# A change to a kernel

A Trainium2 kernel in raw Bass. Each change is traced through the code before it is run; then its result is given, and at the end why.

## The inputs

The reference program's inputs, by name, type and shape:

~~~text
x: float32 [1, 2048, 256]
ctx_768: float32 [1, 1601, 192]
mask_BxS2_bf1: bool [1, 1601]
L0_xattn_g_norm: float32 [256]
L0_xattn_null_kv: float32 [2, 64]
L0_xattn_Wq: float32 [256, 1024]
L0_xattn_Wkv: float32 [192, 2048]
L0_xattn_Wout: float32 [1024, 256]
L0_xattn_g_out: float32 [256]
L0_ffn_k0: bool [512, 1024]
L0_ffn_k1: bool [1024, 1024]
L0_ffn_k2: bool [1024, 256]
L0_ffn_s0: float32 []
L0_ffn_s1: float32 []
L0_ffn_s2: float32 []
~~~

## The kernel

This version passes the check below. Parts that the changes do not touch are left out, as marked.

~~~python
from contextlib import ExitStack
import concourse.bass as bass
from concourse import mybir
F32 = mybir.dt.float32
F32R = mybir.dt.float32r
U8 = mybir.dt.uint8
ALU = mybir.AluOpType
ACT = mybir.ActivationFunctionType
AX = mybir.AxisListType
P = 128
SEQ, DIM = 2048, 256
CTX, CDIM = 1601, 192
HEADS, HD = 16, 64
INNER = HEADS * HD
PAIRS = HEADS // 2
QT = SEQ // P
QB, QW = 4, 512
DC = DIM // P
KEYS = CTX + 1
KT = (KEYS + P - 1) // P
# ... lines 21 to 24 left out
KCH = KPAD // 4
MXW = 402
MXH = 2 * MXW
FF = 1024
FK = FF // P
EPS = 1e-5
SCALE = float(HD) ** -0.5
MASKED = -30000.0
STEPS = QB * KT
RING = 4
CREDIT = 4
assert STEPS % RING == 0 and 4 * MXW >= KEYS and 4 * MXW <= KPAD and KPAD % 4 == 0
L_STEPS = {qb: KT * (qb + 1) + 2 for qb in range(QB - 1)}
def plan_side(first, last):
    plan = {s: [] for s in range(STEPS + 1)}
    if not first:
        plan[2].append(("LP", QB - 1))
    for qb, s in L_STEPS.items():
# ... lines 43 to 48 stand in the diff
            plan[4 + c].append(("Q", c))
        busy = [x for s in L_STEPS.values() for x in (s, s + 1)]
        steps = [s for s in range(SA_FIRST, SA_LAST + 1) if s not in busy]
        halves = 4 * QT
        for i, s in enumerate(steps):
            for j in range(i * halves // len(steps), (i + 1) * halves // len(steps)):
                plan[s].append(("SA", j // (2 * QT), j % (2 * QT) // 2, j % 2))
        plan[31].append(("MX", 0))
        plan[50].append(("MX", 1))
    n = 0
    out = {}
    for s in range(STEPS + 1):
        out[s] = []
        for job in plan[s]:
            out[s].append((n, job))
            n += 1
    return out, n
def plan_head():
    values = iter([("V", h, part) for h in range(2 * KT) for part in range(2)])
    order = [("CT", i) for i in range(CT_N)] + [("K", c) for c in range(4)]
    order += [next(values) for _ in range(V_FIRST)]
    def queries(c):
        return [("XT", 2 * c), next(values), ("XT", 2 * c + 1), next(values), ("Q", c), next(values)]
    order += queries(0) + queries(1)
    n = 0
    for c in range(4):
        for g in range(2):
            for qt in range(4 * c, 4 * c + 4):
                for half in range(2):
                    if (c, g, qt, half) == (3, 1, 13, 1):
                        order.append(("MX", 0))
                    order.append(("SA", g, qt, half))
                    n += 1
                    if n % 7 in (0, 2, 4, 6):
                        order += [job for job in (next(values, None),) if job]
        if c + 2 < 4:
            order += queries(c + 2)
    order.append(("MX", 1))
    assert not list(values)
    out, n = [], 0
    for job in order:
        if job[0] in ("CT", "XT", "V"):
            out.append((None, job))
        else:
            out.append((n, job))
            n += 1
    return out, n
CT_N = (KT + 1) // 2
# ... lines 97 to 105 stand in the diff
assert SIDE_N % 2 == 0 and TOTAL_N % 2 == 0
def gpsimd_sums(g, s, last):
    if g == 0:
        return True
    return s % 3 == 0 if last else SA_FIRST <= s <= SA_LAST + 2 and s % 2 == 0
def plan_chain():
    roots, steps = [], []
    for k in range(8):
        if k < 4:
            roots.append(("A", k))
            steps.append(("A1", k))
        if 1 <= k < 5:
            roots.append(("B", k - 1))
            steps += [("B1", k - 1), ("B2", k - 1), ("B3", k - 1), ("B4", k - 1)]
        if 2 <= k < 6:
            steps.append(("C1", k - 2))
    return {r: n for n, r in enumerate(roots)}, {s: n + 1 for n, s in enumerate(steps)}
SQ, ORDER = plan_chain()
CHAIN_N = len(ORDER)
# ... lines 125 to 132 left out
def xattn_ffn_kernel(nc, x, ctx_in, mask, g_norm, null_kv, wq, wkv, wout, g_out, k0, k1, k2, s0, s1, s2, out):
    v_dram = nc.dram_tensor("v_scratch", [PAIRS, P, KT, P], F32, kind="Internal").ap()
    o_dram = nc.dram_tensor("o_scratch", [PAIRS, P, SEQ], F32, kind="Internal").ap()
    with ExitStack() as es:
        def psum(name, shape):
            return es.enter_context(nc.psum_tensor(name, shape, F32))
        def sem(name):
            return es.enter_context(nc.semaphore(name))
        start = (nc.sbuf_base + 63) // 64 * 64
        at = {"": start}
        def sb(name, shape, dt=F32, region=""):
            size = 1
            for n in shape[1:]:
                size *= n
            size = (size * (1 if dt == U8 else 4) + 63) // 64 * 64
            t = nc.alloc_sbuf_tensor_at(name, shape, dt, offset=at[region])
            at[region] += size
            return t
# ... lines 151 to 156 stand in the diff
        scol = sb("scol", [P, 3])
        s2x8 = sb("s2x8", [P, 1])
        mxh = sb("mxh", [P, 2, QT, 2])
        mx = sb("mx", [P, 2, QT])
        rowbuf = [sb(f"rowbuf{g}", [QT, P], F32R) for g in range(2)]
        wqp = [sb(f"wqp{u}", [P, DC, P]) for u in range(2)]
# ... lines 163 to 165 left out
        def operands(u):
            for g in range(2):
                qdup[u].append(sb(f"qdup{u}{g}", [P, SEQ], F32R))
                qrest[u].append(sb(f"qrest{u}{g}", [P, SEQ], F32R))
                khl[u].append(sb(f"khl{u}{g}", [P, KPAD], F32R))
                krest[u].append(sb(f"krest{u}{g}", [P, KPAD], F32R))
        at["tail0"] = at[""]
        operands(0)
        at["w02"] = at[""]
        xT = sb("xT", [P, DC, SEQ])
        at["head"] = at["tail1"] = at[""]
        operands(1)
# ... lines 178 to 183 stand in the diff
        oraw = [sb(f"oraw{r}", [P, QW]) for r in range(2)]
        rec = [sb(f"rec{r}", [P, QW]) for r in range(2)]
        onorm = [sb(f"onorm{r}", [P, QW]) for r in range(2)]
        end_all = at[""]
        assert end_all <= nc.sbuf_usable_end, end_all
        xs = sb("xs", [P, QT, DIM], region="head")
# ... lines 190 to 195 left out
        grow = sb("grow", [DC, P], region="head")
# ... lines 197 to 201 left out
        assert at["head"] <= end_operands1
        wo_sb = sb("wo_sb", [P, PAIRS, DIM], region="tail0")
        k0raw = sb("k0raw", [P, 2 * DC, FF], U8, region="tail0")
        k1raw = sb("k1raw", [P, FK, FF], U8, region="tail0")
        k2raw = sb("k2raw", [P, FK, DIM], U8, region="tail0")
        otb = sb("otb", [P, PAIRS, QW], region="tail0")
        xres = sb("xres", [P, QT, DIM], region="tail0")
        gout = sb("gout", [P, DIM], region="tail0")
        at["small"] = at["tail0"]
        end_operands0 = at["w02"]
        w0 = sb("w0", [P, DC, FF], F32R, region="w02")
        w2 = sb("w2", [P, FK, DIM], F32R, region="w02")
        assert at["w02"] <= at["tail1"]
        ysb = [sb(f"ysb{r}", [P, DIM], region="tail1") for r in range(2)]
        w1 = sb("w1", [P, FK, FF], F32R, region="tail1")
        yhi = sb("yhi", [P, DC, QW], F32R, region="tail1")
        ylo = sb("ylo", [P, DC, QW], F32R, region="tail1")
        h0hi = sb("h0hi", [P, FK, QW], F32R, region="tail1")
        h0lo = sb("h0lo", [P, FK, QW], F32R, region="tail1")
        h1hi = sb("h1hi", [P, FK, QW], F32R, region="tail1")
        h1lo = sb("h1lo", [P, FK, QW], F32R, region="tail1")
        hf = [sb(f"hf{r}", [P, QW], region="tail1") for r in range(2)]
        fT = [sb(f"fT{m}", [P, QW], region="tail1") for m in range(DC)]
        attn = [sb(f"attn{r}", [P, DIM], region="small") for r in range(2)]
        obuf = [sb(f"obuf{r}", [P, DIM], region="tail1") for r in range(2)]
        cst = [sb(f"cst{r}", [P, 2, 6], region="small") for r in range(2)]
# ... lines 228 to 233 stand in the diff
        ps_o = [psum(f"ps_o{r}", [P, 512]) for r in range(2)]
# ... lines 235 to 241 stand in the diff
        ld_gn, gT_made, gcol_made = sem("ld_gn"), sem("gT_made"), sem("gcol_made")
        ident_made = sem("ident_made")
        clear_ctx = sem("clear_ctx")
# ... lines 245 to 252 left out
        side_made = [sem(f"side_made{r}") for r in range(2)]
        side_free = [sem(f"side_free{r}") for r in range(2)]
# ... lines 255 to 262 left out
        pv_done = sem("pv_done")
        sum_done = [sem(f"sum_done{g}") for g in range(2)]
        o_copied = sem("o_copied")
        rec_made = sem("rec_made")
# ... lines 267 to 273 stand in the diff
        h_made, h_free = sem("h_made"), sem("h_free")
        split_step = sem("split_step")
        cv_made, csd_made = sem("cv_made"), sem("csd_made")
        cstep = sem("cstep")
        stood = sem("stood")
        y_made, yhi_made, y_split = sem("y_made"), sem("yhi_made"), sem("y_split")
# ... lines 280 to 283 left out
        def slot_of(j, pair):
            if pair is None:
                return j % 2, j // 2
            if isinstance(pair[0], int) and pair[0] == 0:
                j += HEAD_N
                return j % 2, j // 2
            j += BEFORE_1
            return j % 2, j // 2 + (pair[0] - 1) * (SIDE_N // 2)
        FIRST_PAIR, LAST_PAIR = (0, 0, 0), (PAIRS - 1, (PAIRS - 1) // 2, (PAIRS - 1) % 2)
        def after(pair):
            if pair is None:
# ... lines 295 to 297 left out
        def pair_loop(eng, body):
            body(FIRST_PAIR, PLAN_FIRST, True, False)
            with eng.Fori(0, PAIRS // 2 - 1) as it:
                body((2 * it + 1, it, 1), PLAN, False, False)
                body((2 * it + 2, it + 1, 0), PLAN, False, False)
            body(LAST_PAIR, PLAN_LAST, False, True)
        def turns_before(b):
            return 0 if isinstance(b, int) and b == 0 else 8 * b - 4
        def add_tile(eng, n, s, g):
            qb, kt = s // KT, s % KT
            a = acc[g][qb % 2][:, :]
            eng.wait_ge(p_made[g], 1 + STEPS * n + s + 1)
# ... lines 310 to 316 stand in the diff
            eng.dma_start(wkp0[u][:, :], wkv[0:P, bass.ds(c, P)]).then_inc(w_loaded[u], 16)
            eng.dma_start(wkp1[u][0:CDIM - P, :], wkv[P:CDIM, bass.ds(c, P)]).then_inc(w_loaded[u], 16)
        @block.sync
        def _(sp):
# ... lines 321 to 358 left out
            for _, job in HEAD:
# ... lines 360 to 365 left out
                elif job == ("K", 3):
                    copy_k(0, 0)
                elif job[0] == "Q":
                    copy_q(0, 0, slice(job[1] * QW, (job[1] + 1) * QW), job[1] + 1, q0_copied[job[1]])
                elif job == ("MX", 0):
                    sp.wait_ge(init, 11)
                    set_shift(0, 0, 0)
                elif job[0] == "MX":
                    set_shift(0, 0, 1)
            def load_ot(b):
                sp.dma_start(otb[:, :, :], o_dram[:, :, bass.ds(b * QW, QW)].rearrange("k p q -> p k q")).then_inc(ot_loaded, 16)
            def body(pair, plan, first, last):
# ... lines 378 to 382 left out
                if not last:
# ... lines 384 to 387 left out
                    if not first:
                        store_o(n - 1, QB - 1)
                        sp.wait_ge(pv_done, CREDIT + STEPS * n)
                    sp.dma_start(vp[nu][:, :, :], v_dram[nn]).then_inc(v_loaded, 16)
                    copy_q(nn, nu, slice(0, SEQ), 4, q_copied)
                else:
                    store_o(n - 1, QB - 1)
                    sp.wait_ge(pv_done, CREDIT + STEPS * n)
                    sp.dma_start(k0raw[:, :, :], k0.rearrange("(c p) n -> p c n", p=P)).then_inc(ld_raw, 16)
                    sp.dma_start(k2raw[:, :, :], k2.rearrange("(c p) n -> p c n", p=P)).then_inc(ld_raw, 16)
                    sp.dma_start(k1raw[:, :, :], k1.rearrange("(c p) n -> p c n", p=P)).then_inc(ld_raw, 16)
                    sp.dma_start(wo_sb[:, :, :], wout.rearrange("(c p) n -> p c n", p=P)).then_inc(ld_tail, 16)
                    sp.dma_start(xres[:, :, :], x[0].rearrange("(t p) d -> p t d", p=P)).then_inc(ld_tail, 16)
                    sp.dma_start(gout[:, :], g_out.unsqueeze(0).broadcast_to([P, DIM])).then_inc(ld_tail, 16)
# ... lines 402 to 407 left out
                if last:
                    sp.wait_ge(o_stored[0], 16 * 2 * PAIRS)
# ... lines 410 to 415 left out
            pair_loop(sp, body)
            def store_out(b):
                for t in range(4):
# ... lines 419 to 430 stand in the diff
            store_out(QB - 1)
            for r in range(2):
                sp.wait_ge(out_stored[r], 16 * (1 + 2 * QB))
        @block.gpsimd
        def _(gp):
            gp.memset(ctxA[:, NULL_TILE, :], 0.0).then_inc(clear_ctx, 1)
            gp.memset(mask8[:, :], 0).then_inc(clear_ctx, 1)
            gp.memset(ident[:, :], 0.0).then_inc(ident_made, 1)
            gp.wait_ge(ident_made, 1)
            gp.affine_select(out=ident[:, :], in_=ident[:, :], compare_op=ALU.not_equal, fill=1.0, base=0,
# ... lines 441 to 444 left out
            gp.wait_ge(clear_ctx, 2)
            gp.memset(wv1[CDIM - P:C1, :], 0.0).then_inc(init, 1)
            for u in range(2):
# ... lines 448 to 453 stand in the diff
            gp.affine_select(out=ctxA[:, NULL_TILE, CDIM + 1:CAUG], in_=ctxA[:, NULL_TILE, CDIM + 1:CAUG],
                             compare_op=ALU.not_equal, fill=1.0, base=-NULL_ROW, pattern=[[0, 1]],
                             channel_multiplier=1).then_inc(null_set, 1)
# ... lines 457 to 476 left out
            def body(pair, plan, first, last):
                n, half, u = pair
                def normalise(n, qb):
                    gp.wait_ge(rec_made, 4 * n + qb + 1)
                    gp.wait_ge(o_copied, 2 + 4 * n + qb + 1)
                    gp.wait_ge(o_stored[qb % 2], 16 * (1 + 2 * n + qb // 2))
                    gp.tensor_tensor(onorm[qb % 2][:, :], oraw[qb % 2][:, :], rec[qb % 2][:, :],
                                     ALU.mult).then_inc(norm_done, 1)
                for s in range(STEPS):
                    for g in range(2):
                        if s % KT and gpsimd_sums(g, s, last):
                            add_tile(gp, n, s, g)
                    if s == L_STEPS[0] - KT + 2 and not first:
                        normalise(n - 1, QB - 1)
# ... lines 491 to 496 stand in the diff
            gp.sem_inc(o_stored[0], 16)
            gp.sem_inc(o_stored[1], 16)
            gp.sem_inc(sum_done[0], CREDIT)
# ... lines 500 to 507 stand in the diff
            act.sem_inc(p_made[0], 1)
            act.sem_inc(p_made[1], 1)
            act.sem_inc(f_free, 3)
            def wait_side(j, pair):
                slot, before = slot_of(j, pair)
                act.wait_ge(side_made[slot], before + 1)
                return slot
            def side(j, job, pair):
                nxt, _, nu = after(pair)
                if job[0] == "K":
                    if job[1] == 0 and pair is not None:
# ... lines 519 to 521 left out
                    slot = wait_side(j, pair)
                    cols = slice(job[1] * KCH, (job[1] + 1) * KCH)
                    for g in range(2):
                        act.activation(khl[nu][g][hi_rows(g), cols], ps_side[slot][hi_rows(g), 0, 0:KCH],
                                       ACT.Copy).then_inc(k_hi, 1)
                elif job[0] == "Q":
                    slot = wait_side(j, pair)
                    cols = slice(job[1] * QW, (job[1] + 1) * QW)
                    for g in range(2):
                        act.activation(qdup[nu][g][hi_rows(g), cols], ps_side[slot][hi_rows(g), 0, :],
                                       ACT.Copy).then_inc(q_hi, 1)
                elif job[0] == "MX":
                    slot = wait_side(j, pair)
                    g = job[1]
                    act.wait_ge(shift_set, 32 * nxt)
                    act.activation(rowbuf[g][:, :], ps_side[slot][0:QT, 0, 0:P], ACT.Copy,
                                   scale=-1.0).then_inc(row_made[g], 1)
                    act.wait_ge(row_made[g], nxt + 1)
                    act.sem_inc(side_free[slot], 1)
            def evac_v(h):
# ... lines 542 to 545 left out
                act.activation(vsb[kt % 2][:, half * 512:(half + 1) * 512], ps_o[h % 2][:, :],
                               ACT.Copy).then_inc(vh_free, 1)
            roots = iter(range(4))
            def root():
                c = next(roots)
                act.wait_ge(ln_var, c + 1)
                act.activation(sd[:, 4 * c:4 * c + 4], mv[:, 4 * c:4 * c + 4, 1], ACT.Sqrt, scale=1.0 + EPS,
                               bias=eps2col[:, :]).then_inc(ln_sd, 1)
            act.wait_ge(init, 5)
            for n, job in HEAD:
                if job[0] == "CT":
# ... lines 557 to 560 left out
                    act.activation(cT0[:, cols], ps_s[i % 2][:, 0:tiles * P], ACT.Copy)
                    act.activation(cT1[:, cols], ps_s[i % 2][0:C1, 2 * P:(2 + tiles) * P], ACT.Copy).then_inc(tr_free, 1)
                    if i >= CT_N - 2:
                        root()
                elif job[0] == "XT":
# ... lines 566 to 568 left out
                    for c in range(DC):
                        copied = act.activation(xT[:, c, t * P:(t + 2) * P], ps_s[i % 2][:, c * 2 * P:(c + 1) * 2 * P],
                                                ACT.Copy, scale=gcol[:, c:c + 1])
                    copied.then_inc(tr_free, 1)
                elif job[0] == "V":
# ... lines 574 to 581 left out
            def body(pair, plan, first, last):
                n, half, u = pair
                def copy_o(n, qb):
                    act.wait_ge(pv_done, CREDIT + STEPS * n + KT * (qb + 1))
                    act.wait_ge(norm_done, 4 * n + qb + 1)
                    act.activation(oraw[qb % 2][:, :], ps_o[qb % 2][:, :], ACT.Copy).then_inc(o_copied, 1)
                for s in range(STEPS):
                    kt = s % KT
                    freed = consumed(s - RING) + CREDIT if s >= RING else consumed(STEPS + s - RING) + CREDIT - (KT - 1) * QB
                    for g in range(2):
                        act.wait_ge(s_made[g], STEPS * n + s + 1)
                        act.wait_ge(pv_done, STEPS * n + s + 1)
                        act.wait_ge(sum_done[g], (KT - 1) * QB * n + freed)
                        act.activation(prob[g][s % RING][:, :], ps_s[g][:, :], ACT.Exp,
                                       bias=keybias[:, kt:kt + 1], scale=SCALE).then_inc(p_made[g], 1)
                    for j, job in plan[s]:
# ... lines 598 to 600 left out
                    if s == 0 and not first:
                        copy_o(n - 1, QB - 1)
                if last:
# ... lines 604 to 627 stand in the diff
                act.wait_ge(h_free, 16 * b + j + 1)
                act.activation(hf[j % 2][:, :], ps_f[j % 3], ACT.Relu, scale=scale).then_inc(h_made, 1)
                act.wait_ge(h_made, 16 * b + j + 1)
                act.sem_inc(f_free, 1)
            def tail(b, with_next):
                for m in range(8):
                    relu(b, m, scol[:, 0:1])
                for m in range(8):
                    if with_next:
                        chain(b + 1, m)
                    relu(b, 8 + m, scol[:, 1:2])
                for m in range(DC):
                    j = 16 + m
                    act.wait_ge(f_made, 18 * b + j + 1)
                    act.activation(fT[m][:, :], ps_f[j % 3], ACT.Copy, scale=s2x8[:, :]).then_inc(fT_made, 1)
                    act.wait_ge(fT_made, DC * b + m + 1)
                    act.sem_inc(f_free, 1)
            act.wait_ge(ld_g, 48)
            act.wait_ge(s2_made, 1)
# ... lines 647 to 650 left out
        def _(dve):
            dve.sem_inc(sum_done[1], CREDIT)
            dve.sem_inc(c_free, 2)
            dve.sem_inc(out_stored[0], 16)
            dve.sem_inc(out_stored[1], 16)
            dve.sem_inc(t_free, 2)
            dve.sem_inc(h_free, 2)
# ... lines 658 to 663 left out
            dve.tensor_scalar(ctxA[:, :, CDIM], m13[:, :], -1.0, 1.0, ALU.mult, ALU.add).then_inc(flag_made, 1)
            dve.tensor_tensor(keybias[:, :], m13[:, :], ctxA[:, :, CDIM + 1], ALU.add).then_inc(keybias_made, 1)
            dve.wait_ge(keybias_made, 1)
            dve.tensor_scalar(keybias[:, :], keybias[:, :], -1.0, -MASKED, ALU.add, ALU.mult).then_inc(keybias_made, 1)
            dve.wait_ge(gT_made, 1)
            dve.tensor_copy(gcol[:, :], ps_o[1][:, 0:DC]).then_inc(gcol_made, 1)
            dve.wait_ge(ld_ctx, 32)
            for i in range(CT_N):
                for kt in range(2 * i, min(2 * i + 2, KT)):
                    masked = dve.tensor_scalar(ctxA[:, kt, 0:CDIM], ctxA[:, kt, 0:CDIM], m13[:, kt:kt + 1], None, ALU.mult)
                masked.then_inc(ctx_masked, 1)
            def statistics(c):
                dve.wait_ge(ld_x[c], 16)
                for t in range(4 * c, 4 * c + 4):
                    dve.bn_stats(st[:, t, :], xs[:, t, :]).then_inc(ln_stats, 1)
                dve.wait_ge(ln_stats, 4 * (c + 1))
                for t in range(4 * c, 4 * c + 4):
                    got = dve.bn_aggr(mv[:, t, :], st[:, t, :])
                got.then_inc(ln_var, 1)
            def normalise(c):
# ... lines 684 to 687 left out
                for t in range(4 * c, 4 * c + 4):
                    dve.tensor_scalar(xs[:, t, :], xs[:, t, :], mv[:, t, 0:1], rs[:, t:t + 1],
                                      ALU.subtract, ALU.mult).then_inc(ln_out, 1)
            def side(j, job, pair):
                nxt, _, nu = after(pair)
                slot, before = slot_of(j, pair)
                if job[0] in "KQ":
                    c = job[1]
                    if job[0] == "K":
                        w, hi, whole, rest, lo_done = KCH, khl, k_hi, khl, k_lo
                    else:
                        w, hi, whole, rest, lo_done = QW, qdup, q_hi, qrest, q_lo
                    cols = slice(c * w, (c + 1) * w)
                    for g in range(2):
                        dve.wait_ge(whole, 8 * nxt + 2 * c + g + 1)
                        rows = lo_rows(g) if job[0] == "K" else hi_rows(g)
                        last = dve.tensor_tensor(rest[nu][g][rows, cols], ps_side[slot][hi_rows(g), 0, 0:w],
                                                 hi[nu][g][hi_rows(g), cols].bitcast(F32), ALU.subtract)
                        last.then_inc(lo_done, 1)
                    dve.wait_ge(lo_done, 8 * nxt + 2 * c + 2)
                    dve.sem_inc(side_free[slot], 1)
                elif job[0] == "SA":
                    _, g, qt, half = job
                    dve.wait_ge(side_made[slot], before + 1)
                    dve.reduce_max(mxh[:, g, qt, half:half + 1], ps_side[slot][:, :, 0:MXW], AX.XY).then_inc(side_free[slot], 1)
# ... lines 713 to 718 stand in the diff
                    dve.wait_ge(side_made[slot], before + 1)
                    dve.wait_ge(norm_done, block + 1)
                    dve.reciprocal(rec[qb % 2][:, :], ps_side[slot][:, 0, :]).then_inc(rec_made, 1)
                    dve.wait_ge(rec_made, block + 1)
                    dve.sem_inc(side_free[slot], 1)
# ... lines 724 to 727 left out
            beside_k = {0: lambda: statistics(2), 1: lambda: statistics(3), 2: lambda: normalise(2), 3: lambda: normalise(3)}
            for j, job in HEAD:
                if j is not None:
# ... lines 731 to 736 stand in the diff
                    for j, job in plan[s]:
# ... lines 738 to 743 stand in the diff
                        dve.tensor_tensor(w0[:, :, :], k0raw[:, 0:DC, :], k0raw[:, DC:2 * DC, :], ALU.subtract).then_inc(w_small_made, 1)
                        dve.tensor_scalar(w2[:, :, :], k2raw[:, :, :], 2.0, -1.0, ALU.mult, ALU.add).then_inc(w_small_made, 1)
# ... lines 746 to 768 stand in the diff
                    dve.sem_inc(stood, 1)
                    step(dve.bn_stats(cst[i % 2][:, 1, :], xr), ("B4", i))
                    dve.sem_inc(stood, 1)
# ... lines 772 to 778 stand in the diff
                        dve.wait_ge(t_made, turns_before(b) + i - 1)
# ... lines 780 to 797 stand in the diff
                dve.tensor_copy(hi[:, j % 8, :], hf[j % 2][:, :]).then_inc(split_step, 1)
                dve.wait_ge(split_step, 16 * b + j + 1)
# ... lines 800 to 811 stand in the diff
                    xr = xres[:, bass.ds(4 * b + t, 1), :].rearrange("p a d -> p (a d)")
# ... lines 813 to 818 stand in the diff
        @block.tensor
        def _(pe):
            pe.sem_inc(pv_done, CREDIT)
            pe.wait_ge(maskf_made, 1)
            pe.wait_ge(ident_made, 2)
            pe.transpose(ps_o[0][:, 0:KT], maskf[:, :], ident[0:KT, 0:KT]).then_inc(maskT_made, 1)
            pe.wait_ge(ld_gn, 16)
            pe.transpose(ps_o[1][:, 0:DC], grow[:, :], ident[0:DC, 0:DC]).then_inc(gT_made, 1)
# ... lines 827 to 840 left out
            def side(j, job, pair):
                nxt, nhalf, nu = after(pair)
                slot, before = slot_of(j, pair)
                if not (pair is None and before == 0):
                    pe.wait_ge(side_free[slot], before)
                ps = ps_side[slot]
                if job[0] == "K":
# ... lines 848 to 850 left out
                    pe.matmul(ps[:, 0, 0:KCH], wkp0[nu][:, :], cT0[:, cols], start=True, stop=False)
                    pe.matmul(ps[:, 0, 0:KCH], wkp1[nu][:, :], cT1[:, cols], start=False, stop=True).then_inc(side_made[slot], 1)
                elif job[0] == "Q":
                    if pair is None:
                        pe.wait_ge(tr_free, CT_N + 2 * job[1] + 2)
                    cols = slice(job[1] * QW, (job[1] + 1) * QW)
                    for c in range(DC):
                        last = pe.matmul(ps[:, 0, :], wqp[nu][:, c, :], xT[:, c, cols], start=(c == 0), stop=(c == DC - 1))
                    last.then_inc(side_made[slot], 1)
                elif job[0] == "SA":
                    _, g, qt, half = job
                    if pair is None and qt % 4 == 0 and half == 0:
                        pe.wait_ge(q0_copied[qt // 4], 32)
                    elif (g, qt, half) == (0, 0, 0):
                        pe.wait_ge(q_copied, 32 * nxt)
                    if (g, qt, half) == (0, 0, 0):
                        pe.wait_ge(k_lo, 8 * (nxt + 1))
                    for j in range(2):
# ... lines 869 to 874 stand in the diff
                    pe.wait_ge(mx_made, 2 * nxt + g + 1)
                    pe.transpose(ps[0:QT, 0, 0:P], mx[:, g, :], ident[:, :]).then_inc(side_made[slot], 1)
                else:
                    qb = job[1]
                    block = QB * (pair[0] - 1 if job[0] == "LP" else pair[0]) + qb
                    for g in range(2):
                        pe.wait_ge(sum_done[g], CREDIT + (KT - 1) * (block + 1))
                        last = pe.matmul(ps[g * HD:(g + 1) * HD, 0, :], ones[:, :], acc[g][qb % 2][:, :], start=True, stop=True)
                    last.then_inc(side_made[slot], 1)
            for n, job in HEAD:
                if job[0] == "CT":
# ... lines 886 to 891 left out
                    for k in range(min(2, KT - 2 * i)):
                        pe.transpose(ps_s[i % 2][:, k * P:(k + 1) * P], ctxA[:, 2 * i + k, 0:P], ident[:, :])
                        last = pe.transpose(ps_s[i % 2][0:C1, (2 + k) * P:(3 + k) * P], ctxA[:, 2 * i + k, P:CAUG], ident[:, :])
# ... lines 895 to 898 left out
                elif job[0] == "XT":
# ... lines 900 to 904 left out
                    for c in range(DC):
                        for k in range(2):
                            last = pe.transpose(ps_s[i % 2][:, (2 * c + k) * P:(2 * c + k + 1) * P],
                                                xs[:, t + k, c * P:(c + 1) * P], ident[:, :])
                    last.then_inc(tr_made, 1)
                elif job[0] == "V":
# ... lines 911 to 914 left out
            def values(n, u, s):
                qb, kt = s // KT, s % KT
                if kt == 0:
                    pe.wait_ge(o_copied, 4 * n + qb + 1)
                for g in range(2):
                    pe.wait_ge(p_made[g], 1 + STEPS * n + s + 1)
                    last = pe.matmul(ps_o[qb % 2][hi_rows(g), :], vp[u][:, kt, hi_rows(g)], prob[g][s % RING][:, :],
                                     start=(kt == 0), stop=(kt == KT - 1))
                last.then_inc(pv_done, 1)
            def body(pair, plan, first, last):
# ... lines 925 to 932 left out
                for s in range(STEPS):
                    qb, kt = s // KT, s % KT
                    qs, ks = slice(qb * QW, (qb + 1) * QW), slice(kt * P, (kt + 1) * P)
                    for g in range(2):
                        pe.wait_ge(p_made[g], 1 + STEPS * n + s)
# ... lines 938 to 940 left out
                    for j, job in plan[s]:
                        side(j, job, pair)
                    if s:
                        values(n, u, s - 1)
                    elif not first:
                        values(n - 1, 1 - u, STEPS - 1)
                    if s == 0:
                        pe.wait_ge(v_loaded, 16 * (n + 1))
# ... lines 949 to 1012 stand in the diff
_INS = ["x", "ctx_768", "mask_BxS2_bf1", "L0_xattn_g_norm", "L0_xattn_null_kv", "L0_xattn_Wq", "L0_xattn_Wkv",
        "L0_xattn_Wout", "L0_xattn_g_out", "L0_ffn_k0", "L0_ffn_k1", "L0_ffn_k2", "L0_ffn_s0", "L0_ffn_s1", "L0_ffn_s2"]
def kernel(**inputs):
# ... lines 1016 to 1020 left out
    for name in _INS:
# ... lines 1022 to 1025 left out
        args.append(nc.dram_tensor(f"in_{name}", a.shape, mybir.dt.from_np(a.dtype), kind="ExternalInput").ap())
    out = nc.dram_tensor("out", (1, SEQ, DIM), F32, kind="ExternalOutput").ap()
# ... lines 1028 to 1030 left out
~~~

## The check

Each version is built for the chip and then run in the instruction-level simulator with its race detector on. The run must end, and the outputs must be finite and agree with the reference within bounds. A version can fail by a data race, a semaphore race, a deadlock, NaN or inf, wrong values, a read of memory that it has not written, or a refusal by the build. The simulator fills memory that was never written with NaN and refuses most reads of bytes that still belong to an earlier tile. The race detector takes semaphore waits and drains, with what follows from them, as order. Queue order serves between TensorE's matmuls and transposes, except in the row-tile case below; on another engine it does not order a compute instruction's write after an earlier compute instruction's read, whatever the distance. It also counts as data races, when nothing orders them, two engines on one PSUM bank and 32-partition quadrant, reads included; two matmuls from different row tiles of one tiling mode into one bank and quadrant; and two Pool instructions in which different Q7 cores both read or both write the same 16 partitions, the cores being counted from each operand's start partition. A wait on an engine's compute instruction covers its earlier compute instructions. Most reads of SBUF or PSUM bytes last written under another tensor's name are refused, padding included.

## Change 1, to the kernel above

~~~diff
--- before.py
+++ after.py
@@ -43,6 +43,8 @@
         plan[s].append(("L", qb))
     if last:
         plan[STEPS].append(("L", QB - 1))
+        plan[C_STEP].append(("C", 0))
+        plan[C_STEP + 2].append(("C", 1))
     else:
         for c in range(4):
             plan[c].append(("K", c))
@@ -97,9 +99,11 @@
 XT_N = QT // 2
 V_FIRST = 7
 SA_FIRST, SA_LAST = 10, 47
+C_STEP = 30
 PLAN_FIRST, FIRST_N = plan_side(True, False)
 PLAN, SIDE_N = plan_side(False, False)
 PLAN_LAST, LAST_N = plan_side(False, True)
+C_JOBS = [n for jobs in PLAN_LAST.values() for n, job in jobs if job[0] == "C"]
 HEAD, HEAD_N = plan_head()
 BEFORE_1 = HEAD_N + FIRST_N
 TOTAL_N = BEFORE_1 + (PAIRS - 2) * SIDE_N + LAST_N
@@ -151,6 +155,7 @@
         ident = sb("ident", [P, P])
         ones = sb("ones", [P, HD])
         epscol = sb("epscol", [P, 1])
+        minus_half = sb("minus_half", [P, 4])
         eps2col = sb("eps2col", [P, 1])
         keybias = sb("keybias", [P, KT])
         gcol = sb("gcol", [P, DC])
@@ -178,6 +183,7 @@
         end_operands1 = at[""]
         cT0 = sb("cT0", [P, KPAD])
         cT1 = sb("cT1", [C1, KPAD])
+        at["vp0"] = at[""]
         vp = [sb(f"vp{u}", [P, KT, P]) for u in range(2)]
         prob = [[sb(f"prob{g}{r}", [P, QW]) for r in range(RING)] for g in range(2)]
         acc = [[sb(f"acc{g}{r}", [P, QW]) for r in range(2)] for g in range(2)]
@@ -228,6 +234,11 @@
         cmv = [sb(f"cmv{r}", [P, 2, 2], region="small") for r in range(2)]
         csd = [sb(f"csd{r}", [P, 2], region="small") for r in range(2)]
         crs = [sb(f"crs{r}", [P, 2], region="small") for r in range(2)]
+        y0 = sb("y0", [P, 4, DIM], region="vp0")
+        y0st = sb("y0st", [P, 4, 6], region="vp0")
+        y0mv = [sb(f"y0mv{r}", [P, 4, 2], region="vp0") for r in range(2)]
+        y0var = [sb(f"y0var{r}", [P, 4], region="vp0") for r in range(2)]
+        y0rs = [sb(f"y0rs{r}", [P, 4], region="vp0") for r in range(2)]
         assert at["tail1"] <= end_all, (at["tail1"], end_all)
         assert at["small"] <= end_operands0, (at["small"], end_operands0)
         ps_s = [psum(f"ps_s{g}", [P, 512]) for g in range(2)]
@@ -235,7 +246,7 @@
         ps_side = [psum(f"ps_side{r}", [P, 2, 512]) for r in range(2)]
         ps_c = ps_s
         ps_t = ps_o
-        ps_f = [ps_side[0][:, 0, :], ps_side[0][:, 1, :], ps_side[1][:, 0, :]]
+        ps_f = [ps_side[0][:, 0, :], ps_side[0][:, 1, :], ps_side[1][:, 1, :]]
         ld_ctx, ld_mask, ld_x, ld_g = sem("ld_ctx"), sem("ld_mask"), [sem(f"ld_x{c}") for c in range(4)], sem("ld_g")
         ld_wv, ld_null = sem("ld_wv"), sem("ld_null")
         init = sem("init")
@@ -267,7 +278,9 @@
         norm_done = sem("norm_done")
         o_stored = [sem(f"o_stored{r}") for r in range(2)]
         ld_tail, ld_raw, ot_loaded = sem("ld_tail"), sem("ld_raw"), sem("ot_loaded")
-        s2_made, w_small_made, w1_made = sem("s2_made"), sem("w_small_made"), [sem("w1_made_act"), sem("w1_made_gpsimd")]
+        s2_made, w_small_made, w1_made = sem("s2_made"), sem("w_small_made"), sem("w1_made")
+        y0_stats, y0_var, y0_root = sem("y0_stats"), sem("y0_var"), sem("y0_root")
+        y0_step, y0_made, half_made = sem("y0_step"), sem("y0_made"), sem("half_made")
         c_made, c_free = sem("c_made"), sem("c_free")
         t_made, t_free = sem("t_made"), sem("t_free")
         f_made, f_free = sem("f_made"), sem("f_free")
@@ -310,7 +323,6 @@
             eng.wait_ge(sum_done[g], CREDIT + (KT - 1) * (QB * n + qb) + kt - 1)
             so_far = prob[g][(s - 1) % RING][:, :] if kt == 1 else a
             eng.tensor_tensor(a, so_far, prob[g][s % RING][:, :], ALU.add).then_inc(sum_done[g], 1)
-        W1_ACT = 3
         def load_pair_weights(eng, n, u):
             c = n * P
             eng.dma_start(wqp[u][:, :, :], wq[:, bass.ds(c, P)].rearrange("(c p) n -> p c n", p=P)).then_inc(w_loaded[u], 16)
@@ -419,12 +431,12 @@
                     sp.wait_ge(res_made, 4 * b + t + 1)
                     sp.dma_start(out[0, bass.ds(b * QW + t * P, P), :], obuf[t % 2][:, :]).then_inc(out_stored[t % 2], 16)
             sp.wait_ge(o_stored[1], 16 * 2 * PAIRS)
-            sp.wait_ge(c_made, 4)
+            sp.wait_ge(y0_var, 2)
             load_ot(1)
             for r in range(2):
                 sp.wait_ge(o_stored[r], 16 * (1 + 2 * PAIRS))
             with sp.Fori(0, QB - 2) as b:
-                sp.wait_ge(c_made, 4 * b + 8)
+                sp.wait_ge(c_made, 4 * b + 4)
                 load_ot(b + 2)
                 store_out(b)
             store_out(QB - 2)
@@ -448,6 +460,7 @@
                 gp.memset(wkp1[u][CDIM - P:C1, :], 0.0).then_inc(init, 1)
             gp.wait_ge(init, 4)
             gp.memset(epscol[:, :], EPS)
+            gp.memset(minus_half[:, :], -0.5).then_inc(half_made, 1)
             gp.memset(eps2col[:, :], EPS * EPS).then_inc(init, 1)
             gp.memset(ctxA[:, 0:NULL_TILE, CDIM + 1:CAUG], 0.0).then_inc(null_set, 1)
             gp.wait_ge(clear_ctx, 1)
@@ -491,6 +504,13 @@
                     for qb, step in L_STEPS.items():
                         if s == step + 2:
                             normalise(n, qb)
+                    if last and s in (C_STEP + 4, C_STEP + 8):
+                        r = (s - C_STEP - 4) // 4
+                        gp.wait_ge(half_made, 1)
+                        gp.wait_ge(y0_var, 2 + r)
+                        gp.tensor_scalar(y0var[r][:, :], y0mv[r][:, :, 1], EPS, None, ALU.add).then_inc(y0_root, 1)
+                        gp.wait_ge(y0_root, 2 * r + 1)
+                        gp.tensor_tensor(y0rs[r][:, :], y0var[r][:, :], minus_half[:, :], ALU.pow).then_inc(y0_root, 1)
                 if last:
                     normalise(n, QB - 1)
             gp.sem_inc(norm_done, 2)
@@ -500,8 +520,8 @@
             pair_loop(gp, body)
             gp.wait_ge(ld_raw, 48)
             gp.wait_ge(pv_done, CREDIT + STEPS * PAIRS)
-            for k in range(W1_ACT, FK):
-                gp.tensor_scalar(w1[:, k, :], k1raw[:, k, :], 2.0, -1.0, ALU.mult, ALU.add).then_inc(w1_made[1], 1)
+            for k in range(FK):
+                gp.tensor_scalar(w1[:, k, :], k1raw[:, k, :], 2.0, -1.0, ALU.mult, ALU.add).then_inc(w1_made, 1)
         @block.scalar
         def _(act):
             act.sem_inc(o_copied, 2)
@@ -604,24 +624,20 @@
                     copy_o(n, QB - 1)
             act.wait_ge(keybias_made, 2)
             pair_loop(act, body)
-            act.wait_ge(ld_raw, 48)
-            act.wait_ge(pv_done, CREDIT + STEPS * PAIRS)
-            for k in range(W1_ACT):
-                act.activation(w1[:, k, :], k1raw[:, k, :], ACT.Copy, scale=2.0, bias=-1.0).then_inc(w1_made[0], 1)
             def sqrt(i, r, n):
                 act.wait_ge(cv_made, n + 1)
                 act.activation(csd[i % 2][:, r:r + 1], cmv[i % 2][:, r, 1:2], ACT.Sqrt, bias=epscol[:, :]).then_inc(csd_made, 1)
             def chain(b, k):
                 if k < 4:
-                    sqrt(k, 0, 8 * b + SQ[("A", k)])
+                    sqrt(k, 0, 8 * (b - 1) + SQ[("A", k)])
                 if 1 <= k < 5:
-                    sqrt(k - 1, 1, 8 * b + SQ[("B", k - 1)])
+                    sqrt(k - 1, 1, 8 * (b - 1) + SQ[("B", k - 1)])
                 if 4 <= k < 8:
                     t = k - 4
                     act.wait_ge(t_made, turns_before(b) + t + 1)
                     act.activation(yhi[:, :, t * P:(t + 1) * P], ps_t[t % 2][:, 0:DIM].rearrange("p (c q) -> p c q", c=DC),
                                    ACT.Copy).then_inc(yhi_made, 1)
-            for k in range(8):
+            for k in range(4, 8):
                 chain(0, k)
             def relu(b, j, scale):
                 act.wait_ge(f_made, 18 * b + j + 1)
@@ -713,6 +729,15 @@
                     if (qt, half) == (QT - 1, 1):
                         dve.wait_ge(side_free[slot], before + 1)
                         dve.reduce_max(mx[:, g, :], mxh[:, g, :, :], AX.X).then_inc(mx_made, 1)
+                elif job[0] == "C":
+                    dve.wait_ge(side_made[slot], before + 1)
+                    dve.wait_ge(pv_done, CREDIT + STEPS * (PAIRS - 1))
+                    for t in range(2 * job[1], 2 * job[1] + 2):
+                        dve.bn_stats(y0st[:, t, :], ps_side[slot][:, t % 2, 0:DIM]).then_inc(y0_stats, 1)
+                    dve.wait_ge(y0_stats, 2 * job[1] + 2)
+                    for t in range(2 * job[1], 2 * job[1] + 2):
+                        got = dve.bn_aggr(y0mv[0][:, t, :], y0st[:, t, :])
+                    got.then_inc(y0_var, 1)
                 elif job[0] in ("L", "LP"):
                     qb = job[1]
                     block = 4 * (pair[0] - 1 if job[0] == "LP" else pair[0]) + qb
@@ -731,6 +756,29 @@
                     side(j, job, None)
                     if job[0] == "K":
                         beside_k[job[1]]()
+            def attn_block_0():
+                dve.wait_ge(y0_root, 2)
+                dve.wait_ge(ld_tail, 48)
+                for i in range(2):
+                    slot, before = slot_of(C_JOBS[i], LAST_PAIR)
+                    for t in range(2 * i, 2 * i + 2):
+                        dve.tensor_scalar(y0[:, t, :], ps_side[slot][:, t % 2, 0:DIM], y0mv[0][:, t, 0:1], y0rs[0][:, t:t + 1],
+                                          ALU.subtract, ALU.mult).then_inc(y0_step, 1)
+                for i in range(2):
+                    slot, before = slot_of(C_JOBS[i], LAST_PAIR)
+                    dve.wait_ge(y0_step, 2 * i + 2)
+                    dve.sem_inc(side_free[slot], 1)
+                for t in range(4):
+                    dve.tensor_tensor(y0[:, t, :], y0[:, t, :], gout[:, :], ALU.mult).then_inc(y0_step, 1)
+                dve.wait_ge(y0_step, 8)
+                dve.tensor_tensor(xres[:, 0:4, :], xres[:, 0:4, :], y0[:, :, :], ALU.add).then_inc(y0_step, 1)
+                dve.wait_ge(y0_step, 9)
+                for t in range(4):
+                    dve.bn_stats(y0st[:, t, :], xres[:, t, :]).then_inc(y0_stats, 1)
+                dve.wait_ge(y0_stats, 8)
+                for t in range(4):
+                    got = dve.bn_aggr(y0mv[1][:, t, :], y0st[:, t, :])
+                got.then_inc(y0_var, 1)
             def body(pair, plan, first, last):
                 n, half, u = pair
                 for s in range(STEPS):
@@ -738,6 +786,13 @@
                         side(j, job, pair)
                     if s % KT and not gpsimd_sums(1, s, last):
                         add_tile(dve, n, s, 1)
+                    if last and s == C_STEP + 4:
+                        attn_block_0()
+                    if last and s == C_STEP + 8:
+                        dve.wait_ge(y0_root, 4)
+                        for t in range(4):
+                            dve.tensor_scalar(y0[:, t, :], xres[:, t, :], y0mv[1][:, t, 0:1], y0rs[1][:, t:t + 1],
+                                              ALU.subtract, ALU.mult).then_inc(y0_made, 1)
                     if last and s == 20:
                         dve.wait_ge(ld_raw, 48)
                         dve.wait_ge(ld_g, 48)
@@ -746,23 +801,23 @@
                         dve.tensor_scalar(s2x8[:, :], scol[:, 2:3], 8.0, None, ALU.mult).then_inc(s2_made, 1)
             pair_loop(dve, body)
             def chain(b, k):
-                base = CHAIN_N * b
+                base = CHAIN_N * (b - 1)
                 def step(instruction, key):
                     instruction.then_inc(cstep, 1)
                     dve.wait_ge(cstep, base + ORDER[key])
                 if k < 4:
                     i = k
-                    dve.wait_ge(c_made, 4 * b + i + 1)
+                    dve.wait_ge(c_made, 4 * (b - 1) + i + 1)
                     step(dve.bn_stats(cst[i % 2][:, 0, :], ps_c[i % 2][:, 0:DIM]), ("A1", i))
                     dve.sem_inc(stood, 1)
                     dve.bn_aggr(cmv[i % 2][:, 0, :], cst[i % 2][:, 0, :]).then_inc(cv_made, 1)
                 if 1 <= k < 5:
                     i = k - 1
-                    dve.wait_ge(csd_made, 8 * b + SQ[("A", i)] + 1)
+                    dve.wait_ge(csd_made, 8 * (b - 1) + SQ[("A", i)] + 1)
                     step(dve.reciprocal(crs[i % 2][:, 0:1], csd[i % 2][:, 0:1]), ("B1", i))
                     dve.tensor_scalar(attn[i % 2][:, :], ps_c[i % 2][:, 0:DIM], cmv[i % 2][:, 0, 0:1], crs[i % 2][:, 0:1],
                                       ALU.subtract, ALU.mult).then_inc(c_free, 1)
-                    dve.wait_ge(c_free, 2 + 4 * b + i + 1)
+                    dve.wait_ge(c_free, 2 + 4 * (b - 1) + i + 1)
                     step(dve.tensor_tensor(attn[i % 2][:, :], attn[i % 2][:, :], gout[:, :], ALU.mult), ("B2", i))
                     xr = xres[:, bass.ds(4 * b + i, 1), :].rearrange("p a d -> p (a d)")
                     step(dve.tensor_tensor(xr, xr, attn[i % 2][:, :], ALU.add), ("B3", i))
@@ -772,7 +827,7 @@
                     dve.bn_aggr(cmv[i % 2][:, 1, :], cst[i % 2][:, 1, :]).then_inc(cv_made, 1)
                 if 2 <= k < 6:
                     i = k - 2
-                    dve.wait_ge(csd_made, 8 * b + SQ[("B", i)] + 1)
+                    dve.wait_ge(csd_made, 8 * (b - 1) + SQ[("B", i)] + 1)
                     step(dve.reciprocal(crs[i % 2][:, 1:2], csd[i % 2][:, 1:2]), ("C1", i))
                     xr = xres[:, bass.ds(4 * b + i, 1), :].rearrange("p a d -> p (a d)")
                     if i >= 2:
@@ -780,18 +835,17 @@
                     dve.tensor_scalar(ysb[i % 2][:, :], xr, cmv[i % 2][:, 1, 0:1], crs[i % 2][:, 1:2],
                                       ALU.subtract, ALU.mult).then_inc(y_made, 1)
                 if 4 <= k < 8:
-                    t = k - 4
-                    dve.wait_ge(yhi_made, 4 * b + t + 1)
-                    dve.tensor_tensor(ylo[:, :, t * P:(t + 1) * P], ps_t[t % 2][:, 0:DIM].rearrange("p (c q) -> p c q", c=DC),
-                                      yhi[:, :, t * P:(t + 1) * P].bitcast(F32), ALU.subtract).then_inc(y_split, 1)
-                    dve.wait_ge(y_split, 4 * b + t + 1)
-                    dve.sem_inc(t_free, 1)
+                    rest_of_y(b, k - 4)
+            def rest_of_y(b, t):
+                dve.wait_ge(yhi_made, 4 * b + t + 1)
+                dve.tensor_tensor(ylo[:, :, t * P:(t + 1) * P], ps_t[t % 2][:, 0:DIM].rearrange("p (c q) -> p c q", c=DC),
+                                  yhi[:, :, t * P:(t + 1) * P].bitcast(F32), ALU.subtract).then_inc(y_split, 1)
+                dve.wait_ge(y_split, 4 * b + t + 1)
+                dve.sem_inc(t_free, 1)
             dve.wait_ge(pv_done, CREDIT + STEPS * PAIRS)
-            dve.wait_ge(ld_tail, 48)
-            chain(0, 0)
+            for i in range(4):
+                rest_of_y(0, i)
             side(*PLAN_LAST[STEPS][0], LAST_PAIR)
-            for k in range(1, 8):
-                chain(0, k)
             def split(b, j):
                 hi, lo = (h0hi, h0lo) if j < 8 else (h1hi, h1lo)
                 dve.wait_ge(h_made, 16 * b + j + 1)
@@ -800,12 +854,15 @@
                 dve.tensor_tensor(lo[:, j % 8, :], hf[j % 2][:, :], hi[:, j % 8, :].bitcast(F32),
                                   ALU.subtract).then_inc(h_free, 1)
             def tail(b, with_next):
-                for j in range(8):
+                for j in range(2, 8):
                     split(b, j)
                 for j in range(8):
                     if with_next:
                         chain(b + 1, j)
                     split(b, 8 + j)
+                if with_next:
+                    for j in range(2):
+                        split(b + 1, j)
                 for t in range(4):
                     dve.wait_ge(t_made, 8 * b + (8 if with_next else 4) + t + 1)
                     dve.wait_ge(out_stored[t % 2], 16 * (1 + 2 * b + t // 2))
@@ -813,6 +870,8 @@
                     dve.tensor_tensor(obuf[t % 2][:, :], ps_t[t % 2][:, 0:DIM], xr, ALU.add).then_inc(res_made, 1)
                     dve.wait_ge(res_made, 4 * b + t + 1)
                     dve.sem_inc(t_free, 1)
+            for j in range(2):
+                split(0, j)
             with dve.Fori(0, QB - 1) as b:
                 tail(b, True)
             tail(QB - 1, False)
@@ -869,6 +928,15 @@
                         cols = slice(half * MXH + j * MXW, half * MXH + (j + 1) * MXW)
                         last = pe.matmul(ps[:, j, 0:MXW], qdup[nu][g][:, qt * P:(qt + 1) * P], khl[nu][g][:, cols],
                                          start=True, stop=True)
+                    last.then_inc(side_made[slot], 1)
+                elif job[0] == "C":
+                    if job[1] == 0:
+                        pe.wait_ge(ot_loaded, 16)
+                        pe.wait_ge(ld_tail, 48)
+                    for t in range(2 * job[1], 2 * job[1] + 2):
+                        for k in range(PAIRS):
+                            last = pe.matmul(ps[:, t % 2, 0:DIM], otb[:, k, t * P:(t + 1) * P], wo_sb[:, k, :],
+                                             start=(k == 0), stop=(k == PAIRS - 1))
                     last.then_inc(side_made[slot], 1)
                 elif job[0] == "MX":
                     g = job[1]
@@ -949,64 +1017,67 @@
                 if last:
                     values(n, u, STEPS - 1)
             pair_loop(pe, body)
-            pe.wait_ge(ld_tail, 48)
             def project_out(b, t):
                 if t == 0:
                     pe.wait_ge(ot_loaded, 16 * (b + 1))
-                pe.wait_ge(c_free, 4 * b + t + 1)
+                pe.wait_ge(c_free, 4 * (b - 1) + t + 1)
                 for k in range(PAIRS):
                     last = pe.matmul(ps_c[t % 2][:, 0:DIM], otb[:, k, t * P:(t + 1) * P], wo_sb[:, k, :],
                                      start=(k == 0), stop=(k == PAIRS - 1))
                 last.then_inc(c_made, 1)
-            def turn_y(b, t):
-                pe.wait_ge(y_made, 4 * b + t + 1)
+            def turn_y(b, t, tile):
                 pe.wait_ge(t_free, turns_before(b) + t + 1)
                 for c in range(DC):
-                    last = pe.transpose(ps_t[t % 2][:, c * P:(c + 1) * P], ysb[t % 2][:, c * P:(c + 1) * P], ident[:, :])
+                    last = pe.transpose(ps_t[t % 2][:, c * P:(c + 1) * P], tile[:, c * P:(c + 1) * P], ident[:, :])
                 last.then_inc(t_made, 1)
             def chain(b, k):
                 if k < 4:
                     project_out(b, k)
                 else:
-                    turn_y(b, k - 4)
-            chain(0, 0)
+                    t = k - 4
+                    pe.wait_ge(y_made, 4 * (b - 1) + t + 1)
+                    turn_y(b, t, ysb[t % 2])
             side(*PLAN_LAST[STEPS][0], LAST_PAIR)
-            for k in range(1, 4):
-                chain(0, k)
-            pe.wait_ge(o_copied, 2 + 4 * PAIRS)
-            for k in range(4, 8):
-                chain(0, k)
-            for r in range(2):
-                pe.wait_ge(side_free[r], TOTAL_N // 2)
+            pe.wait_ge(y0_made, 4)
+            for t in range(4):
+                if t < 2:
+                    pe.wait_ge(o_copied, 2 + 4 * PAIRS - 1 + t)
+                turn_y(0, t, y0[:, t, :])
+            pe.wait_ge(side_free[0], TOTAL_N // 2)
+            pe.wait_ge(side_free[1], TOTAL_N // 2 - 1)
             pe.wait_ge(w_small_made, 2)
-            def layer(b, j, weights, m, hi, lo, depth):
+            def layer(b, j, weights, m, hi, lo, depth, inputs_split=None):
                 pe.wait_ge(f_free, 18 * b + j + 1)
                 for k in range(depth):
+                    if inputs_split is not None:
+                        pe.wait_ge(h_free, 2 + inputs_split + k + 1)
                     for part in (hi, lo):
                         last = pe.matmul(ps_f[j % 3], weights[:, k, m * P:(m + 1) * P], part[:, k, :],
                                          start=(k == 0 and part is hi), stop=(k == depth - 1 and part is lo))
                 last.then_inc(f_made, 1)
+            def first_tiles(b):
+                pe.wait_ge(y_split, 4 * b + 4)
+                for m in range(2):
+                    layer(b, m, w0, m, yhi, ylo, DC)
             def tail(b, with_next):
-                pe.wait_ge(y_split, 4 * b + 4)
-                for m in range(8):
+                for m in range(2, 8):
                     layer(b, m, w0, m, yhi, ylo, DC)
-                pe.wait_ge(w1_made[0], W1_ACT)
-                pe.wait_ge(w1_made[1], FK - W1_ACT)
+                pe.wait_ge(w1_made, FK)
                 for m in range(8):
                     if with_next:
                         chain(b + 1, m)
-                    if m == 0:
-                        pe.wait_ge(h_free, 2 + 16 * b + 8)
-                    layer(b, 8 + m, w1, m, h0hi, h0lo, FK)
-                pe.wait_ge(h_free, 2 + 16 * b + 16)
+                    layer(b, 8 + m, w1, m, h0hi, h0lo, FK, 16 * b if m == 0 else None)
                 for m in range(DC):
-                    layer(b, 16 + m, w2, m, h1hi, h1lo, FK)
+                    layer(b, 16 + m, w2, m, h1hi, h1lo, FK, 16 * b + 8 if m == 0 else None)
+                if with_next:
+                    first_tiles(b + 1)
                 pe.wait_ge(fT_made, DC * (b + 1))
                 for t in range(4):
                     pe.wait_ge(t_free, 8 * b + (8 if with_next else 4) + t + 1)
                     for c in range(DC):
                         last = pe.transpose(ps_t[t % 2][:, c * P:(c + 1) * P], fT[c][:, t * P:(t + 1) * P], ident[:, :])
                     last.then_inc(t_made, 1)
+            first_tiles(0)
             with pe.Fori(0, QB - 1) as b:
                 tail(b, True)
             tail(QB - 1, False)
~~~

### Trace

1. Hunks in order.
 - Plan: two "C" jobs in the last pair, at steps 30 and 32. `C_STEP`, `C_JOBS` added.
 - SBUF: `minus_half`; region "vp0" with `y0`, `y0st`, `y0mv`, `y0var`, `y0rs` laid over `vp[0]`.
 - PSUM: `ps_f[2]` moves to bank 1 of `ps_side[1]`.
 - Semaphores: `w1_made` becomes one; `y0_*` and `half_made` are added.
 - SP: `load_ot(1)` gated on `y0_var`; `c_made` count lowered by 4.
 - Pool: pow-based root for block 0; all eight `w1` tiles.
 - ScalarE: `w1` share and its two waits removed; chain counts use `b - 1`; block 0 runs `for k in range(4, 8): chain(0, k)`.
 - VectorE: C statistics, `attn_block_0`, `y0` output, `rest_of_y`, reordered splits.
 - TensorE: C matmuls, `turn_y` with a tile argument, `first_tiles`, finer `h_free` waits.

2. Plan and slots. The last pair now has LP, L0, L1, C0, C1, L2, L3, so LAST_N goes from 5 to 7 and parity holds. TOTAL_N is even, so L3 takes slot 1; backwards, L2 is slot 0, C1 slot 1, C0 slot 0. L3 uses bank 0 of `ps_side[1]`, and `ps_f[2]` is now bank 1, last used by C1. TensorE waits for `side_free[1]` at `TOTAL_N // 2 - 1`, which includes C1. Closed by that wait.

3. The vp0 overlay. KT is 13, so `vp[0]` is 6656 bytes; the new tensors take 4096+128+128+128+128 = 4608. Pair 7 has u=1 and reads `vp[1]`. Does pair 6 still read `vp[0]`? VectorE waits `dve.wait_ge(pv_done, CREDIT + STEPS * (PAIRS - 1))` before its first `y0st` write, and Pool follows through `y0_var`. Closed.

4. Block 0 on VectorE and Pool. `y0_stats` reaches 2, 4, then 8; `y0_var` reaches 1, 2, 3; `y0_root` reaches 1, 2 and then 3, 4. Pool at s=34 waits for `y0_var` 2, from C1 at step 32, and VectorE at s=34 waits for `y0_root` 2. Pool at s=38 waits for `y0_var` 3, from VectorE's s=34. Is there a cycle through the shared sums? Pool adds g=1 only at multiples of 3; at 36 it needs VectorE's s=35, which follows the s=34 exchange. No cycle. The write-after-read on `y0st` is ordered because `y0_root` 2 follows `y0_var` 2, which follows the first aggregations. `y0_step` orders the in-place `y0` work at 4, 8 and 9.

5. C on TensorE waits for `ot_loaded` 16 at step 30. The store of block 0 can follow Pool's s=17. The lines that place `load_ot(0)` among the other stores are left out, so a hang there cannot be shown or excluded.

6. SP counts. Block 0 no longer increments `c_made`, so block 1 ends at 4, and `4 * b + 4` at b=0 gates the load of block 2 correctly. `load_ot(1)` waits for `y0_var` 2, which follows `side_made` of C1, hence all reads of `otb`. Closed.

7. ScalarE, block 0, by hand. The old loop ran `chain(0, k)` for k = 0 to 7. The new one runs k = 4 to 7, evidently meant for the `yhi` copies only. Does k=4 reach anything else? The body has three guards: `if k < 4`, `if 1 <= k < 5` and `if 4 <= k < 8`. At k=4 the first is false, but the second is true:
 `sqrt(k - 1, 1, 8 * (b - 1) + SQ[("B", k - 1)])`.
 From `plan_chain` the roots are A0=0, A1=1, B0=2, A2=3, B1=4, A3=5, B2=6, B3=7. The call is therefore `sqrt(3, 1, -8 + 7)`, with n = -1.

8. Inside that call: `act.wait_ge(cv_made, n + 1)` is a wait for 0, which holds nothing back. Then an ACTIVATE reads `cmv[1][:, 1, 1:2]`, writes `csd[1][:, 1:2]` and increments `csd_made`. Who has written `cmv[1]`? Its only writers are the `bn_aggr` lines of VectorE's `chain`. VectorE no longer calls `chain(0, ...)`: after `pv_done` it runs `rest_of_y(0, i)`, then L3, then `split(0, 0)`. Its first chain call is `chain(b + 1, 0)` in `tail`. That comes after `split(0, j)`, which needs `h_made`, hence ScalarE's relu, hence ScalarE already past this instruction. So `cmv[1]` is unwritten on every schedule.

9. What do those bytes hold? `cmv` is in region "small", which starts after `gout` inside the `operands(0)` area. tail0 takes 8192+4096+8192+2048+16384+16384+1024 = 56320 bytes, then `attn` 2048 and `cst` 128, so `cmv` starts near 58496. That is under the old u=0 operands, which earlier pairs filled. The read finds another tensor's bytes or none, and either is refused.

10. Further effect of that call: `csd_made` is one ahead. In `chain(1, 1)` VectorE waits for `csd_made` at `SQ[("A", 0)] + 1` = 1, already met by the stray increment, so its reciprocal of `csd[0]` is not ordered after the A0 root. That would be a data race, but in tail(0), well after step 8.

11. The removed ScalarE waits (`ld_raw`, `pv_done`). `yhi` lies over u=1 operands; ScalarE waits for `t_made`, from a transpose after all TensorE reads of that pair. The Trainium skill's TensorE page states that matmuls start and complete in program order. Closed.

12. End of pair 7. `turn_y(0, 0)` waits for `o_copied` 33, freeing `ps_o[0]`; t=1 waits for 34, freeing `ps_o[1]`. t=2 needs `t_free` 3 from `rest_of_y(0, 0)`, which VectorE runs before L3. Neither `copy_o(7, 3)` nor this path needs VectorE's L3. No cycle.

13. Tail. `first_tiles(b + 1)` needs `f_free` up to 18(b+1)+2, that is, 18(b+1)-1 releases after the credit of 3; ScalarE's relus and fT copies supply them. `split(b + 1, 0)` waits for `h_made` through TensorE work later than `layer(b, 15)`, so `h0hi` is free. `h_free` waits of `2 + 16*b + k + 1` match the split order. All eight `w1` tiles come from Pool and `w1_made` is waited for at 8. Pool's pow on two SBUF fp32 operands: the Trainium skill does not say whether it is allowed.

14. Weighing. The stray `sqrt(3, 1, -1)` at `chain(0, 4)` is certain on every schedule and precedes the shifted-count race of step 10. The unseen place of `load_ot(0)` and the builder's view of pow or of a wait for 0 are only possibilities. The forecast is a refused read of `cmv[1]`, which holds no data of its own.

Verdict before the run: it reads memory that it has not written, or goes out of bounds (chance of passing: 4 in 100).

### Result

The version read memory that it had not written, or went out of bounds.

~~~text
RuntimeError: Attempt to read data for sbuf tensor cmv1_150 (id: 107) accessed memory that's potentially conflicting with
  - krest01_75 (line 152, 
~~~

## Trying a fix

Steps 7 to 9 found this: `cmv1_150` is the `cmv[1]` of the stray root, and `krest01_75` the old operand under it; the message is cut after line 152. Block 0 must make only its `yhi` copies, which also removes step 10's early `csd_made`. VectorE and TensorE already separate theirs.

~~~diff
--- before.py
+++ after.py
@@ -634,10 +634,11 @@
                     sqrt(k - 1, 1, 8 * (b - 1) + SQ[("B", k - 1)])
                 if 4 <= k < 8:
-                    t = k - 4
-                    act.wait_ge(t_made, turns_before(b) + t + 1)
-                    act.activation(yhi[:, :, t * P:(t + 1) * P], ps_t[t % 2][:, 0:DIM].rearrange("p (c q) -> p c q", c=DC),
-                                   ACT.Copy).then_inc(yhi_made, 1)
-            for k in range(4, 8):
-                chain(0, k)
+                    top_of_y(b, k - 4)
+            def top_of_y(b, t):
+                act.wait_ge(t_made, turns_before(b) + t + 1)
+                act.activation(yhi[:, :, t * P:(t + 1) * P], ps_t[t % 2][:, 0:DIM].rearrange("p (c q) -> p c q", c=DC),
+                               ACT.Copy).then_inc(yhi_made, 1)
+            for t in range(4):
+                top_of_y(0, t)
             def relu(b, j, scale):
                 act.wait_ge(f_made, 18 * b + j + 1)
~~~

Block 0 now makes four `yhi` copies and no root, so `cmv[1]` is first read after its `bn_aggr` in block 1, and `csd_made` counts exactly eight roots per later block. `yhi_made` still gains four per block, and no space changes. The remaining risk is a second fault hidden behind the refusal, in the tail or the left-out loads; the printed counts and waits there agree, so a pass is likely. Chance of passing: 85 in 100.

The patched version passed the check.

The run confirms the cause: with block 0 limited to its `yhi` copies, the refused read of `cmv[1]` is gone and no other fault shows. It tested the single hunk whole, on the schedules the simulator ran; the patched version was not run on a chip. This is a cure: `top_of_y` removes the stray root and its increment, adds no order and gives up no overlap or part of the change. The printed code shows no other place to mend.

## Why change 1 failed

The deciding rule is the check's: most reads of bytes last written under another tensor's name are refused, this ACTIVATE's among them. In the kernel before the change, VectorE's `chain(0, k)` wrote `cmv`, and the same ScalarE call waited for `cv_made` 8.

By the printed code, and not run, the stray call would not change a chip's output. Its root goes to `csd[1][:, 1:2]`, and the B1 root of block 1 overwrites that before VectorE reads it. The order holds although `csd_made` is one ahead: ScalarE makes each root in `chain(b + 1, m)` before `relu(b, 8 + m)`, and VectorE waits for that relu's `h_made` in `split(b, 8 + m)` before the next chain call, which is the one that reads the root.

The trace in hindsight. The forecast named the right fault. Steps 7 and 8 decided it, and both hold; the numbers of step 9 recount correctly. Step 10 is right that `csd_made` is one ahead, but wrong that this leaves a data race, and step 14 repeats the error. Between VectorE's `chain(1, 0)` and `chain(1, 1)` stands `split(0, 8)`, whose wait for `h_made` 9 covers the earlier A0 root; each later root is covered in the same way. Its pass settles, for the check only, the doubts of step 5 (which rested on left-out lines about `load_ot(0)`) and step 13 (Pool's `pow`).

To carry over. When one block of a software-pipelined chain is moved elsewhere and its loop trimmed to the later trips, run the first kept trip through every guard: overlapping stages can still fire, with a wait target of zero and an extra semaphore increment.
